# A change to a kernel

A Trainium2 kernel in raw Bass. Each change is traced through the code before it is run; then its result is given, and at the end why.

## The inputs

From the reference program:

~~~python
kernel_name = 'mk_adaln_d1_jaxref_r4_8c4886'
_drawn_inputs = setup_inputs
def setup_inputs(seed: int=0):
    np.random.seed(seed)
    _w = jnp.asarray
    def _L0_attn_setup():
        import jax, jax.numpy as jnp
        import numpy as np
        B, S, D = (4, 512, 256)
        key = jax.random.key(seed)
        k1, k2 = jax.random.split(key)
        x = jax.random.normal(k1, (B, S, D), dtype=jnp.float32)
        W = jax.random.normal(k2, (2 * D, D), dtype=jnp.float32) * 0.02
        return {'x': x, 'W': W}
    _L0_attn_in = _L0_attn_setup()
    def _L0_ffn_setup():
        import jax, jax.numpy as jnp
        import numpy as np
        H = 256
        I = 128
        E = 32
        TOP_K = 6
        N_GROUP = 8
        TOPK_GROUP = 4
        SCALE = 2.5
        N_SHARED = 2
        SI = I * N_SHARED
        B, S = (2, 256)
        key = jax.random.key(seed)
        ks = jax.random.split(key, 8)
        x = jax.random.normal(ks[0], (B, S, H), jnp.float32)
        gate_weight = jax.random.normal(ks[1], (E, H), jnp.float32) * 0.02
        e_score_correction_bias = jax.random.normal(ks[2], (E,), jnp.float32) * 0.01
        experts_gate_up = jax.random.normal(ks[3], (E, 2 * I, H), jnp.float32) * 0.02
        experts_down = jax.random.normal(ks[4], (E, H, I), jnp.float32) * 0.02
        shared_gate_w = jax.random.normal(ks[5], (SI, H), jnp.float32) * 0.02
        shared_up_w = jax.random.normal(ks[6], (SI, H), jnp.float32) * 0.02
        shared_down_w = jax.random.normal(ks[7], (H, SI), jnp.float32) * 0.02
        return {'x': x, 'gate_weight': gate_weight, 'e_score_correction_bias': e_score_correction_bias, 'experts_gate_up': experts_gate_up, 'experts_down': experts_down, 'shared_gate_w': shared_gate_w, 'shared_up_w': shared_up_w, 'shared_down_w': shared_down_w}
    _L0_ffn_in = _L0_ffn_setup()
    _L0_c = _w((lambda *s: np.random.randn(*s).astype(np.float32) * 0.05)(8, 256))
    _L0_wmod = _w((lambda *s: np.random.randn(*s).astype(np.float32) * 0.05)(256, 6 * 256) * 256 ** (-0.5))
    _d = {'L0_attn_x': _L0_attn_in['x'], 'L0_attn_W': _L0_attn_in['W'], 'L0_ffn_gate_weight': _L0_ffn_in['gate_weight'], 'L0_ffn_e_score_correction_bias': _L0_ffn_in['e_score_correction_bias'], 'L0_ffn_experts_gate_up': _L0_ffn_in['experts_gate_up'], 'L0_ffn_experts_down': _L0_ffn_in['experts_down'], 'L0_ffn_shared_gate_w': _L0_ffn_in['shared_gate_w'], 'L0_ffn_shared_up_w': _L0_ffn_in['shared_up_w'], 'L0_ffn_shared_down_w': _L0_ffn_in['shared_down_w'], 'L0_c': _L0_c, 'L0_wmod': _L0_wmod}
    _x0 = _d['L0_attn_x']
    _d['L0_attn_x'] = jax.random.normal(jax.random.fold_in(jax.random.key(seed), 1), (8, 512, 256), dtype=_x0.dtype)
    del _x0
    return _d
def setup_inputs(seed=0):
    import zlib
    import numpy as np
    out = dict(_drawn_inputs(seed))
    spreads = {}
    factors = {'L0_ffn_gate_weight': 8.0,
     'L0_ffn_e_score_correction_bias': 8.0,
     'L0_ffn_experts_gate_up': 8.0,
     'L0_ffn_experts_down': 8.0,
     'L0_ffn_shared_gate_w': 8.0,
     'L0_ffn_shared_up_w': 8.0,
     'L0_ffn_shared_down_w': 8.0}
    for name, (base, spread) in spreads.items():
        noise = np.random.default_rng([zlib.crc32(name.encode()), seed]).standard_normal(out[name].shape)
        drawn = base * np.exp(spread * noise) if base else spread * noise
        out[name] = jnp.asarray(drawn.astype(out[name].dtype))
    for name, factor in factors.items():
        out[name] = (out[name] * factor).astype(out[name].dtype)
    return out
~~~

## The kernel

This version passes the check below. Parts that the changes do not touch are left out, as marked.

~~~python
from contextlib import ExitStack
import concourse.bass as bass
from concourse import mybir
P = 128
ALU = mybir.AluOpType
ACT = mybir.ActivationFunctionType
AX = mybir.AxisListType
F32 = mybir.dt.float32
BF16 = mybir.dt.bfloat16
I32 = mybir.dt.int32
U32 = mybir.dt.uint32
I16 = mybir.dt.int16
LN_EPS = 1e-5
MIN_GATE = 0.25
MASKED = -1e30
NO_VALUE, CHOSEN = -3e38, -2e38
N_GROUP, TOPK_GROUP, TOP_K, ROUTE_SCALE = 8, 4, 6, 2.5
SA, CA, GA, SB, CB, GB = range(6)
RSQRT_SEED = 0x5F3759DF
NEWTON = 3
XG = 8
YT = 8
PE_ROWS = 4
def build_adaln_block(nc, x, wT, gateT, bias, guT, dnT, sguT, sdnT, cT, wmod, out):
    B, S, D = x.shape
    E = gateT.shape[1]
    I = dnT.shape[1]
    SI = sdnT.shape[0]
    KD = D // P
    KI = SI // P
    NT = S // P
    T = B * S
    NM = 6 * D
    EG = E // N_GROUP
    CAP = T + P
    ROWS = E * CAP + P
    DEST, WEIGHT, ROW = D, D + E // 2, D + E // 2 + E
    BLOCKS = T * TOP_K // P + E
    NH = -(-BLOCKS // P)
    SURE = ((B - 1) * S * TOP_K - E * (P - 1)) // P // XG * XG
    SLOTS = 2 * E + 1
    LAST_TABLE = 5
    assert NH == 2 and P <= SURE
    with ExitStack() as ctx:
        def sb(name, shape, dt=F32):
            return ctx.enter_context(nc.sbuf_tensor(name, shape, dt))
        def sem(name):
            return ctx.enter_context(nc.semaphore(name))
        xs = sb("xs", [P, B * NT, D])
# ... lines 50 to 57 left out
        earlier = sb("earlier", [P, P], BF16)
        ones_bf = sb("ones_bf", [P, P], BF16)
        before = sb("before", [P, N_GROUP, N_GROUP])
# ... lines 61 to 69 left out
        wT_s = early(KD * 2 * D).rearrange("p (k n) -> p k n", k=KD)
        normal_x = early(NT * D).rearrange("p (t d) -> p t d", t=NT)
# ... lines 72 to 84 left out
        st = sb("st", [P, 2 * NT, 6])
# ... lines 86 to 91 left out
        rows = [sb(f"rows{p}", [P, NT, ROW]) for p in (0, 1)]
        hT = sb("hT", [P, KD, S])
        KT = sb("KT", [P, KD, S])
        V = sb("V", [P, NT, D])
        h2T = sb("h2T", [P, KD, S])
# ... lines 97 to 100 left out
        sh = sb("sh", [P, KI, S])
# ... lines 102 to 150 left out
        gate_dram = nc.dram_tensor("gate_dram", [2, B, D], F32)
        sorted_dram = nc.dram_tensor("sorted_dram", [ROWS, ROW], F32)
        y_dram = nc.dram_tensor("y_dram", [T * TOP_K, D], F32)
        bank = [ctx.enter_context(nc.psum_tensor(f"bank{i}", [P, 512], F32)) for i in range(8)]
        gate_bank = bank[7]
        modT_bank = [bank[n][:, 0:2 * KD * B].rearrange("p (j k b) -> p j k b", j=2, k=KD) for n in (3, 5)]
        MODT = {SA: 0, CA: 1, SB: 2, CB: 3}
# ... lines 158 to 167 left out
        gates_ready = sem("gates_ready")
        gates_stored = sem("gates_stored")
        ga_loaded = sem("ga_loaded")
        h_returned = sem("h_returned")
        rows_returned = sem("rows_returned")
# ... lines 173 to 179 left out
        attend_steps = sem("attend_steps")
# ... lines 181 to 185 left out
        modT_ready = sem("modT_ready")
# ... lines 187 to 189 left out
        h_ready = sem("h_ready")
        h_turned = sem("h_turned")
        hT_ready = sem("hT_ready")
        kt_mm = sem("kt_mm")
        KT_ready = sem("KT_ready")
# ... lines 195 to 202 left out
        o_scaled = sem("o_scaled")
        x2_ready = sem("x2_ready")
        h2_ready = sem("h2_ready")
# ... lines 206 to 212 left out
        rank_read = sem("rank_read")
# ... lines 214 to 219 left out
        share_gated = sem("share_gated")
        share_added = sem("share_added")
# ... lines 222 to 247 left out
        def apart(eng):
            eng.sem_inc(waits_apart, 1)
        def run_batches(eng, front, attention):
            front(0, 0, 0)
            attention(0, 0, 0, False, True)
            attention(1, 0, 1, True, True)
            with eng.Fori(1, B // 2 - 1) as m:
                attention(2 * m, m, 0, True, True)
                attention(2 * m + 1, m, 1, True, True)
            attention(B - 2, B // 2 - 1, 0, True, True)
            attention(B - 1, B // 2 - 1, 1, True, False)
        def attended_in(i):
            return bank[7 if i < NT - 1 else 5]
        def turned_in(i):
            return bank[6 if i < NT - 1 else 4]
        def first_slot(b):
            return 0 if isinstance(b, int) and b == 0 else NT
        def chain(eng, steps, base):
            done = [0]
            def link(ins):
                done[0] += 1
                ins.then_inc(steps, 1)
                eng.wait_ge(steps, base + done[0])
            link.done = done
            return link
        def run_blocks(eng, stages, skew, begin_turn=None, later=None):
            deep = max(skew)
            def one(r, q, k):
                for stage, s in zip(stages, skew):
                    if isinstance(r, int) and not 0 <= r - s < BLOCKS:
                        continue
                    stage(r - s, q + (k - s) // XG, (k - s) % XG, k - s)
# ... lines 280 to 294 left out
        def tile_of(buf, b, i):
            return buf[:, bass.ds(NT * b + i, 1), :].rearrange("p a d -> p (a d)")
# ... lines 297 to 385 left out
        def _(pool):
# ... lines 387 to 415 left out
            def scatter(b, p, tiles, columns=range(TOP_K)):
                pool.wait_ge(pos_ready, b + 1)
                apart(pool)
                pool.wait_ge(h2_ready, 2 * (b + 1))
                apart(pool)
                for t in tiles:
                    for j in columns:
                        g.indirect_dma_start(
                            out=sorted_dram[:, :], out_offset=bass.IndirectOffsetOnAxis(
                                ap=pos[p][:, t, j:j + 1].bitcast(U32), axis=0),
                            in_=rows[p][:, t, :], in_offset=None).then_inc(scattered[p], 16)
            def add_share(b):
                pool.wait_ge(share_gated, b + 1)
                apart(pool)
                for c in range(NT // 2):
                    two = xs[:, bass.ds(NT * b + 2 * c, 2), :]
                    last = g.tensor_tensor(two, two, sh[:, c, :].rearrange("p (a d) -> p a d", a=2), ALU.add)
                last.then_inc(share_added, 1)
            def front(b, m, p):
                pass
            def attention(b, m, p, late, more):
                if not (isinstance(b, int) and b < 2):
                    scatter(b - 2, p, LATER)
                if late:
                    add_share(b - 1)
                    scatter(b - 1, 1 - p, SOONER)
            SOONER, LATER = range(NT - 1), range(NT - 1, NT)
            run_batches(pool, front, attention)
            scatter(B - 2, B % 2, LATER)
            add_share(B - 1)
            scatter(B - 1, (B - 1) % 2, range(NT // 2))
            def scatter_outputs(i, q, n, at):
                pool.wait_ge(dest_ready, i + 1)
                apart(pool)
                pool.wait_ge(y_ready, i + 1)
                apart(pool)
                g.indirect_dma_start(
# ... lines 453 to 460 left out
        def _(pe):
            mm = nc.tensor.matmul
            def turn_h(b, p):
                pe.wait_ge(front_normal, NT * b + NT)
                if isinstance(b, int) and b == 0:
                    turned_to = [bank[1], bank[4]]
                else:
                    turned_to = bank
                if not (isinstance(b, int) and b < 2):
                    pe.wait_ge(share_gated, b - 1)
                for k in range(KD):
                    for t in range(NT):
                        last = nc.tensor.transpose(turned_to[k][:, P * t:P * (t + 1)], normal_x[:, t, P * k:P * (k + 1)],
                                                   ident[:])
                    last.then_inc(h_turned, 1)
            pe.wait_ge(silu_c_steps, 3)
            def turned_modulation(n):
                for k in range(KD):
                    for kk in range(KD):
                        last = mm(modT_bank[MODT[n] // 2][:, MODT[n] % 2, k, :], wmod_s[:, kk, D * n + P * k:D * n + P * (k + 1)],
                                  silu_c[:, kk, :], start=(kk == 0), stop=(kk == KD - 1))
                return last
# ... lines 483 to 493 left out
            turned_modulation(SB)
            turned_modulation(CB).then_inc(modT_mm, 1)
            pe.wait_ge(w_loaded, 16 * 3)
            def front(b, m, p):
                if not (isinstance(b, int) and b == 0):
                    turn_h(b, p)
                pe.wait_ge(hT_ready, KD * b + KD)
                if not (isinstance(b, int) and b < 2):
                    pe.wait_ge(rank_read, b - 1)
                for c in range(KD):
                    for k in range(KD):
                        last = mm(bank[2 + c][:], wT_s[:, k, P * c:P * (c + 1)], hT[:, k, :],
                                  start=(k == 0), stop=(k == KD - 1))
                    last.then_inc(kt_mm, 1)
                for t in range(NT):
                    if t % 2 == 0:
                        pe.wait_ge(KT_ready, KD * b + t // 2 + 1)
                    for k in range(KD):
                        last = mm(bank[2 + t // 2][:, D * (t % 2):D * (t % 2 + 1)], hT[:, k, P * t:P * (t + 1)],
                                  wT_s[:, k, D:2 * D], start=(k == 0), stop=(k == KD - 1))
                    if t % 2 == 1:
                        last.then_inc(v_mm, 1)
            def back(source, bank_of, tiles):
                for t in tiles:
                    for k in range(KD):
                        at = D * (t % 2) + P * k
                        last = nc.tensor.transpose(bank_of[:, at:at + P], source[:, k, P * t:P * (t + 1)], ident[:])
                return last
            def back_h(b):
                back(hT, bank[6], range(0, 2)).then_inc(h_returned, 1)
                back(hT, bank[1], range(2, 4)).then_inc(h_returned, 1)
            def share(b, c):
                if c == 0:
                    pe.wait_ge(V_ready, 2 * (b + 1) + 2 if not (isinstance(b, int) and b == B - 1) else 2 * B)
                else:
                    pe.wait_ge(share_hidden, KI * b + c)
                for n in range(2):
                    if c == 0 and n == 1:
                        pe.wait_ge(h2_ready, 2 * b + 1)
                        back(h2T, bank[1], range(2, 4)).then_inc(rows_returned, 1)
                    for k in range(KD):
                        last = mm(bank[2 + n][:], sgu_s[:, k, SI * n + P * c:SI * n + P * (c + 1)], h2T[:, k, :],
                                  start=(k == 0), stop=(k == KD - 1))
                last.then_inc(share_mm, 1)
            def share_out(b):
                pe.wait_ge(share_hidden, KI * b + KI)
                pe.wait_ge(h2_ready, 2 * b + 2)
                for t in range(NT):
                    for c in range(KI):
                        last = mm(bank[t // 2][:, D * (t % 2):D * (t % 2 + 1)], sh[:, c, P * t:P * (t + 1)],
                                  sdn_s[:, c, :], start=(c == 0), stop=(c == KI - 1))
                last.then_inc(share_down, 1)
            def rank_of(b):
                pe.wait_ge(share_hidden, KI * b + KI)
                pe.wait_ge(sel_ready, b + 1)
                flat = sel[:].rearrange("p t e -> p (t e)")
                mm(bank[2][:, 0:NT * E], earlier[:], flat, start=True, stop=False, skip_group_check=True)
                for t in range(1, NT):
                    mm(bank[2][:, E * t:E * NT], ones_bf[:], flat[:, 0:E * (NT - t)], start=False, stop=(t == NT - 1),
                       skip_group_check=True)
                for t in range(NT):
                    last = mm(bank[3][:, 0:E], ones_bf[:], sel[:, t, :], start=(t == 0), stop=(t == NT - 1))
                last.then_inc(rank_mm, 1)
            def score(b, i):
                keys = P * (i + 1)
                for k in range(KD):
                    mm(bank[4 + i % 2][:, 0:keys], hT[:, k, P * i:P * (i + 1)], KT[:, k, 0:keys],
                       start=(k == 0), stop=False)
                mm(bank[4 + i % 2][:, P * i:keys], ident_bf[:], causal[:], start=False, stop=True
                   ).then_inc(scored, 1)
            def attention(b, m, p, late, more):
                def turn(i):
                    pe.wait_ge(probs_ready, NT * b + i + 1)
                    for j in range(i + 1):
                        last = nc.tensor.transpose(turned_in(i)[:, P * j:P * (j + 1)], probs[i % 2][:, P * j:P * (j + 1)],
                                                   ident[:])
                    last.then_inc(probs_turned, 1)
                def attend(i):
                    pe.wait_ge(pT_ready, NT * b + i + 1)
                    if i == 0:
                        pe.wait_ge(V_ready, 2 * b + 2)
                        if late:
                            pe.wait_ge(esig_ready, b)
                    elif i < NT - 1:
                        pe.wait_ge(o_scaled, NT * b + i)
                    for j in range(i + 1):
                        last = mm(attended_in(i)[:, 0:D], pT_s[i % 2][:, P * j:P * (j + 1)], V[:, j, :], start=(j == 0),
                                  stop=(j == i))
                    last.then_inc(attended, 1)
                if not late:
                    score(b, 0)
                    pe.wait_ge(modT_ready, 2)
                    score(b, 1)
                    back_h(b)
                    pe.wait_ge(h_ready, 2)
                if late:
                    if isinstance(b, int) and b == 1 or not isinstance(b, int) or b:
# ... lines 591 to 599 left out
                attend(1)
                if late:
                    rank_of(b - 1)
                    share_out(b - 1)
                turn(2)
                turn(3)
                attend(2)
                attend(3)
                if more:
                    front(b + 1, None, 1 - p)
                    score(b + 1, 0)
                    pe.wait_ge(o_scaled, NT * (b + 1))
                    score(b + 1, 1)
                    back_h(b + 1)
                pe.wait_ge(norm2_normal, NT * b + NT)
                if late and not more:
                    pe.wait_ge(share_gated, b)
                for k in range(KD):
                    if more and k == 1:
                        pe.wait_ge(h_ready, 2 * (b + 2))
                    for t in range(NT):
                        last = nc.tensor.transpose(bank[k][:, P * t:P * (t + 1)], normal_x[:, t, P * k:P * (k + 1)],
                                                   ident[:])
                    last.then_inc(h2_turned, 1)
                pe.wait_ge(h2T_ready, KD * b + KD)
                for t in range(NT):
                    for k in range(KD):
                        last = mm(bank[7][:, E * t:E * (t + 1)], h2T[:, k, P * t:P * (t + 1)], gateT_s[:, k, :],
                                  start=(k == 0), stop=(k == KD - 1))
                last.then_inc(logits_mm, 1)
                back(h2T, bank[1], range(0, 2)).then_inc(rows_returned, 1)
            run_batches(pe, front, attention)
            def turn_table(bank_of, columns):
                for c in columns:
                    for j, values in enumerate((table_e, table_r)):
                        at = P * (j * len(columns) + c - columns[0])
                        last = nc.tensor.transpose(bank_of[0:1, at:at + P], values[:, c:c + 1], ident[:])
                last.then_inc(table_turned, 1)
            pe.wait_ge(rank_read, B - 1)
            share(B - 1, 0)
            pe.wait_ge(table_ready, 1)
            turn_table(bank[6], range(NH))
            share(B - 1, 1)
            share_out(B - 1)
            rank_of(B - 1)
            pe.wait_ge(share_gated, B)
            pe.wait_ge(table_loaded, 1)
            pe.wait_ge(down_loaded, 16)
# ... lines 648 to 689 left out
        def _(act):
# ... lines 691 to 698 left out
            def normal_front(b, p):
# ... lines 700 to 707 left out
                normal(b, first_slot(b), front_normal)
            def normal_rows(b, p, m):
                act.wait_ge(stats_ready, b + 2)
                apart(act)
                normal(b, 0, norm2_normal)
            def return_h(b, p):
                if not (isinstance(b, int) and b < 2):
                    act.wait_ge(o_scaled, NT * (b - 1))
                for c, n in enumerate((6, 1)):
                    act.wait_ge(h_returned, 2 * b + c + 1)
                    copy(h[p][:, 2 * c:2 * c + 2, :].rearrange("p a d -> p (a d)"), bank[n][:]).then_inc(h_ready, 1)
            def return_rows(b, p, m, c):
                if c == 0 and not (isinstance(b, int) and b < 2):
                    act.wait_ge(scattered[p], 16 * NT * TOP_K * m)
                act.wait_ge(rows_returned, 2 * b + c + 1)
                copy(rows[p][:, 2 * c:2 * c + 2, 0:D], bank[1][:].rearrange("p (a d) -> p a d", a=2)
                     ).then_inc(h2_ready, 1)
            def modulate(out, source, b, k, scale, offset):
                one = lambda n: modT[:, MODT[n], k, bass.ds(b, 1)]
                return a(out, source, ACT.Identity, bias=one(offset), scale=one(scale))
            def front(b, m, p):
                if isinstance(b, int) and b == 0:
                    act.wait_ge(modT_ready, 1)
                for k in range(KD):
                    act.wait_ge(h_turned, KD * b + k + 1)
                    apart(act)
                    turned = [bank[1], bank[4]][k] if isinstance(b, int) and b == 0 else bank[k]
                    modulate(hT[:, k, :], turned[:], b, k, CA, SA).then_inc(hT_ready, 1)
                for c in range(KD):
                    act.wait_ge(kt_mm, KD * b + c + 1)
                    copy(KT[:, c, :], bank[2 + c][:]).then_inc(KT_ready, 1)
                for c in range(2):
                    act.wait_ge(v_mm, 2 * b + c + 1)
                    copy(V[:, 2 * c:2 * c + 2, :].rearrange("p a d -> p (a d)"), bank[2 + c][:]).then_inc(V_ready, 1)
                return_h(b, p)
                if not (isinstance(b, int) and b == 0):
                    normal_rows(b - 1, 1 - p, m if p == 1 else m - 1)
            def share(b, c):
                act.wait_ge(share_mm, KI * b + c + 1)
                a(th[:], bank[2][:], ACT.Tanh, scale=0.5).then_inc(tanh_ready, 1)
            def attention(b, m, p, late, more):
                def exps(i):
                    keys = P * (i + 1)
                    act.wait_ge(max_ready, NT * b + i + 1)
                    if i >= 2:
                        act.wait_ge(probs_turned, NT * b + i - 1)
                    a(probs[i % 2][:, 0:keys], bank[4 + i % 2][:, 0:keys], ACT.Exp, bias=negmax[:, i:i + 1],
                      accum_out=rowsum[:, i:i + 1]).then_inc(probs_ready, 1)
                def copy_turned(i):
                    act.wait_ge(probs_turned, NT * b + i + 1)
                    if i >= 2:
                        act.wait_ge(attended, NT * b + i - 1)
                    copy(pT_s[i % 2][:, 0:P * (i + 1)], turned_in(i)[:, 0:P * (i + 1)]).then_inc(pT_ready, 1)
                exps(0)
                exps(1)
                if late:
                    return_rows(b - 1, 1 - p, m if p == 1 else m - 1, 1)
                    share(b - 1, 0)
                copy_turned(0)
                exps(2)
                if late:
                    share(b - 1, 1)
                copy_turned(1)
                exps(3)
                if more:
                    normal_front(b + 1, 1 - p)
                copy_turned(2)
                copy_turned(3)
                if more:
                    front(b + 1, m + 1 if p == 1 else m, 1 - p)
                else:
                    normal_rows(b, p, m)
                if isinstance(b, int) and b == 0:
                    act.wait_ge(modT_ready, 2)
                for k in range(KD):
                    act.wait_ge(h2_turned, KD * b + k + 1)
                    apart(act)
                    modulate(h2T[:, k, :], bank[k][:], b, k, CB, SB).then_inc(h2T_ready, 1)
                act.wait_ge(logits_mm, b + 1)
                a(esig[:].rearrange("p t e -> p (t e)"), bank[7][:, 0:NT * E], ACT.Exp, scale=-1.0
                  ).then_inc(esig_ready, 1)
                return_rows(b, p, m, 0)
            normal_front(0, 0)
            run_batches(act, front, attention)
            return_rows(B - 1, (B - 1) % 2, (B - 1) // 2, 1)
            share(B - 1, 0)
            share(B - 1, 1)
            def copy_rows(i, q, n, at):
                act.wait_ge(xg_turned, i + 1)
                if not (isinstance(i, int) and i < 2):
                    act.wait_ge(gu_mm, i - 1)
                copy(xgT[n % 2], bank[n % 2][:, 0:D]).then_inc(xgT_ready, 1)
# ... lines 800 to 816 left out
        def _(dve):
# ... lines 818 to 821 left out
            link(v.reciprocal(sig_c[:], sig_c[:]))
            v.tensor_tensor(silu_c[:], sig_c[:], cT_s[:], ALU.mult).then_inc(silu_c_steps, 1)
            dve.wait_ge(consts_ready, 1)
            STAT_STEPS = 5 + 3 * NEWTON
            def statistics(k, elements):
                n = NT * len(elements)
                link = chain(dve, stat_steps, STAT_STEPS * k)
                for t in range(NT):
                    last = v.bn_stats(st[:, t, :], tile_of(xs, elements[0], t))
                link(last)
                apart(dve)
                if len(elements) > 1:
                    dve.wait_ge(sums_ahead, k + 1)
                    apart(dve)
                for t in range(n):
                    last = v.bn_aggr(mv[:, t, :], st[:, t, :])
                link(last)
                y, var = rs_y[:, 0:n], rs_v[:, 0:n]
                link(v.tensor_scalar(var, mv[:, 0:n, 1], LN_EPS, None, ALU.add))
                link(v.tensor_scalar(rs_i[:, 0:n], var.bitcast(I32), 1, None, ALU.logical_shift_right))
                link(v.tensor_scalar(y.bitcast(I32), rs_i[:, 0:n], -1.0, float(RSQRT_SEED), ALU.mult, ALU.add))
                for step in range(NEWTON):
                    link(v.tensor_tensor(rs_a[:, 0:n], y, y, ALU.mult))
                    link(v.scalar_tensor_tensor(out=rs_b[:, 0:n], in0=rs_a[:, 0:n], scalar=-0.5, in1=var,
                                                op0=ALU.mult, op1=ALU.mult))
                    link(v.scalar_tensor_tensor(out=y, in0=rs_b[:, 0:n], scalar=1.5, in1=y,
                                                op0=ALU.add, op1=ALU.mult))
                assert link.done[0] == STAT_STEPS, link.done
                v.scalar_tensor_tensor(out=shift[:, 0:n], in0=mv[:, 0:n, 0], scalar=-1.0, in1=y, op0=ALU.mult,
                                       op1=ALU.mult).then_inc(stats_ready, 1)
            def sum_ahead(b):
                for t in range(NT):
                    last = v.bn_stats(st[:, NT + t, :], tile_of(xs, b, t))
                last.then_inc(sums_ahead, 1)
            def turned_modulation(half):
                dve.wait_ge(modT_mm, half + 1)
                v.tensor_copy(modT[:, 2 * half], modT_bank[half][:, 0])
                v.tensor_scalar(modT[:, 2 * half + 1], modT_bank[half][:, 1], 1.0, None, ALU.add
                                ).then_inc(modT_ready, 1)
            def front(b, m, p):
                turned_modulation(1)
                link = chain(dve, gate_steps, 0)
                dve.wait_ge(gate_mm, 1)
                link(v.tensor_scalar(sign, gate_bank[0:B, :], 0.0, 2.0, ALU.is_ge, ALU.mult))
                link(v.scalar_tensor_tensor(out=gates, in0=sign, scalar=1.0, in1=gate_bank[0:B, :], op0=ALU.subtract,
                                            op1=ALU.mult))
                link(v.tensor_scalar(gates, gates, MIN_GATE, None, ALU.max))
                v.scalar_tensor_tensor(out=gates, in0=sign, scalar=1.0, in1=gates, op0=ALU.subtract, op1=ALU.mult
                                       ).then_inc(gates_ready, 1)
            CHOOSE = 9
# ... lines 872 to 895 left out
            SELECT = 4
# ... lines 897 to 911 left out
            def read_ranks(b):
                dve.wait_ge(rank_mm, b + 1)
                v.tensor_tensor(sfc[:], bank[2][:, 0:NT * E].rearrange("p (t e) -> p t e", t=NT),
                                base[:].rearrange("p (a e) -> p a e", a=1).to_broadcast([P, NT, E]), ALU.add
                                ).then_inc(rank_steps, 1)
                dve.wait_ge(rank_steps, b + 1)
                v.tensor_tensor(base[:], base[:], bank[3][:, 0:E], ALU.add).then_inc(rank_read, 1)
            PLACE = 6
            def place(b, p):
                link = chain(dve, place_steps, PLACE * b)
                flat = lambda tile: tile[:].rearrange("p t e -> p (t e)")
                per_token = lambda tile: tile[:].rearrange("p (t a) -> p t a", a=1).to_broadcast([P, NT, E])
                v.tensor_tensor_scan(flat(chosen_so_far), flat(sel), flat(sel), 0.0, ALU.add, ALU.max)
                v.scalar_tensor_tensor(out=place_of[:], in0=sfc[:], scalar=1.0, in1=sel[:], op0=ALU.add, op1=ALU.mult)
                link(v.tensor_tensor(weight[:], sel[:], scores[:], ALU.mult))
                link(v.tensor_reduce(tsum[:], weight[:], AX.X, ALU.add))
                link(v.tensor_scalar(tsum[:], tsum[:], 1e-20, None, ALU.add))
                v.tensor_tensor(rows[p][:, :, DEST:WEIGHT].bitcast(I16), chosen_so_far[:], per_token(dest0), ALU.add)
                apart(dve)
                for t in range(NT):
                    last = v.max(p8[:, t, :], place_of[:, t, :])
                link(last)
                link(v.reciprocal(tsum[:], tsum[:]))
                link(v.scalar_tensor_tensor(out=rows[p][:, :, WEIGHT:ROW], in0=weight[:], scalar=ROUTE_SCALE,
                                            in1=per_token(tsum), op0=ALU.mult, op1=ALU.mult))
                assert link.done[0] == PLACE, link.done
                v.tensor_scalar(dest0[:], dest0[:], float(S * TOP_K), None, ALU.add)
                v.tensor_scalar(pos[p][:], p8[:, :, 0:TOP_K], -1.0, None, ALU.add).then_inc(pos_ready, 1)
            def share(b, c):
                dve.wait_ge(tanh_ready, KI * b + c + 1)
                if c == 0 and not (isinstance(b, int) and b == 0):
                    dve.wait_ge(share_added, b)
                    apart(dve)
                v.scalar_tensor_tensor(out=th[:], in0=th[:], scalar=1.0, in1=bank[2][:], op0=ALU.add, op1=ALU.mult
                                       ).then_inc(share_steps, 1)
                dve.wait_ge(share_steps, KI * b + c + 1)
                v.scalar_tensor_tensor(out=sh[:, c, :], in0=th[:], scalar=0.5, in1=bank[3][:], op0=ALU.mult,
                                       op1=ALU.mult).then_inc(share_hidden, 1)
            def gate_share(b):
                dve.wait_ge(share_down, b + 1)
                gb = tile_of(gb_all, 0, b).rearrange("p (a d) -> p a d", a=1).to_broadcast([P, 2, D])
                halves = [sh[:, c, :].rearrange("p (a d) -> p a d", a=2) for c in range(NT // 2)]
                for c in range(NT // 2):
                    last = v.tensor_tensor(halves[c], bank[c][:].rearrange("p (a d) -> p a d", a=2), gb, ALU.mult)
                last.then_inc(share_gated, 1)
            def attention(b, m, p, late, more):
                def row_max(b, i):
                    dve.wait_ge(scored, NT * b + i + 1)
                    v.tensor_reduce(negmax[:, i:i + 1], bank[4 + i % 2][:, 0:P * (i + 1)], AX.X, ALU.max, negate=True
                                    ).then_inc(max_ready, 1)
                steps = chain(dve, attend_steps, 2 * NT * b)
                def output(i):
                    if i % 2 == 0:
                        dve.wait_ge(h_ready, 2 * b + i // 2 + 1)
                        apart(dve)
                    dve.wait_ge(attended, NT * b + i + 1)
                    steps(v.reciprocal(rinv[:, i:i + 1], rowsum[:, i:i + 1]))
                    v.scalar_tensor_tensor(out=t1, in0=attended_in(i)[:, 0:D], scalar=rinv[:, i:i + 1], in1=h[p][:, i, :],
                                           op0=ALU.mult, op1=ALU.add).then_inc(o_scaled, 1)
                    dve.wait_ge(o_scaled, NT * b + i + 1)
                    steps(v.tensor_tensor(t2[i % 2], t1, tile_of(ga_all, 0, b), ALU.mult))
                    v.tensor_tensor(tile_of(xs, b, i), tile_of(xs, b, i), t2[i % 2], ALU.add).then_inc(x2_ready, 1)
                if late:
                    choose_groups(b - 1)
                    share(b - 1, 0)
                    choose_experts(b - 1, 1 - p)
                else:
                    row_max(b, 0)
                    row_max(b, 1)
                row_max(b, 2)
                if isinstance(b, int) and b == 0:
                    dve.wait_ge(ga_loaded, 16)
                    apart(dve)
                output(0)
                if late:
                    share(b - 1, 1)
                row_max(b, 3)
                output(1)
                if late:
                    read_ranks(b - 1)
                if late:
                    gate_share(b - 1)
                output(2)
                if not (isinstance(b, int) and (b == 0 or b >= B - 2)):
                    sum_ahead(b + 2)
                output(3)
                if isinstance(b, int) and b == 0:
                    dve.wait_ge(gb_loaded, 16)
                    apart(dve)
                    dve.wait_ge(x_rest_loaded, 16 * (B - 2))
                    apart(dve)
                    sum_ahead(2)
                dve.wait_ge(x2_ready, NT * b + NT)
                apart(dve)
                dve.wait_ge(front_normal, NT * (b + 2) if more else NT * B)
                apart(dve)
                if late:
                    dve.wait_ge(norm2_normal, NT * b)
                    apart(dve)
                statistics(b + 1, [b] if isinstance(b, int) and b >= B - 2 else [b, b + 2])
                if more:
                    row_max(b + 1, 0)
                    row_max(b + 1, 1)
                if late:
                    place(b - 1, 1 - p)
            for q in (0, 1):
                dve.wait_ge(x_loaded[q], 16)
                apart(dve)
            sum_ahead(1)
# ... lines 1021 to 1024 left out
            def blocks_of_experts(rounding, out):
                table_link(v.tensor_tensor(rows_of[:], base[:], area[:], ALU.subtract))
                table_link(v.tensor_scalar(blocks_i[:], rows_of[:], float(rounding), None, ALU.add))
                table_link(v.tensor_scalar(blocks_i[:], blocks_i[:], P.bit_length() - 1, None,
                                           ALU.logical_shift_right))
                table_link(v.tensor_copy(out[:], blocks_i[:]))
# ... lines 1031 to 1071 left out
            read_ranks(B - 1)
            dve.wait_ge(rank_read, B)
            v.tensor_copy(base_i[:], base[:]).then_inc(base_ready, 1)
            gate_share(B - 1)
            place(B - 1, (B - 1) % 2)
            blocks_of_experts(P - 1, blocks_f)
            table_link(v.tensor_tensor(rest[:], blocks_f[:], full[:], ALU.subtract))
            running_sum(rest[:], cum[:, E:2 * E])
            table_link(v.tensor_tensor(cum_ex[:], cum[:, E:2 * E], rest[:], ALU.subtract))
# ... lines 1081 to 1134 left out
def kernel(**inputs):
# ... lines 1136 to 1150 left out
    args = [nc.dram_tensor(k, a.shape, mb.dt.from_np(a.dtype), kind="ExternalInput").ap() for k, a in arrays.items()]
    out = nc.dram_tensor("out", f["L0_attn_x"].shape, mb.dt.float32, kind="ExternalOutput").ap()
# ... lines 1153 to 1156 left out
~~~

## The check

Each version is built for the chip and then run in the instruction-level simulator with its race detector on. The run must end, and the outputs must be finite and agree with the reference within bounds. A version can fail by a data race, a semaphore race, a deadlock, NaN or inf, wrong values, a read of memory that it has not written, or a refusal by the build. The simulator fills memory that was never written with NaN and refuses most reads of bytes that still belong to an earlier tile. The race detector takes semaphore waits and drains, with what follows from them, as order. Queue order serves between TensorE's matmuls and transposes, except in the row-tile case below; on another engine it does not order a compute instruction's write after an earlier compute instruction's read, whatever the distance. It also counts as data races, when nothing orders them, two engines on one PSUM bank and 32-partition quadrant, reads included; two matmuls from different row tiles of one tiling mode into one bank and quadrant; and two Pool instructions in which different Q7 cores both read or both write the same 16 partitions, the cores being counted from each operand's start partition. A wait on an engine's compute instruction covers its earlier compute instructions. Most reads of SBUF or PSUM bytes last written under another tensor's name are refused, padding included.

## Change 1, to the kernel above

~~~diff
--- before.py
+++ after.py
@@ -424,25 +424,16 @@
                             out=sorted_dram[:, :], out_offset=bass.IndirectOffsetOnAxis(
                                 ap=pos[p][:, t, j:j + 1].bitcast(U32), axis=0),
                             in_=rows[p][:, t, :], in_offset=None).then_inc(scattered[p], 16)
-            def add_share(b):
-                pool.wait_ge(share_gated, b + 1)
-                apart(pool)
-                for c in range(NT // 2):
-                    two = xs[:, bass.ds(NT * b + 2 * c, 2), :]
-                    last = g.tensor_tensor(two, two, sh[:, c, :].rearrange("p (a d) -> p a d", a=2), ALU.add)
-                last.then_inc(share_added, 1)
             def front(b, m, p):
                 pass
             def attention(b, m, p, late, more):
                 if not (isinstance(b, int) and b < 2):
                     scatter(b - 2, p, LATER)
                 if late:
-                    add_share(b - 1)
                     scatter(b - 1, 1 - p, SOONER)
             SOONER, LATER = range(NT - 1), range(NT - 1, NT)
             run_batches(pool, front, attention)
             scatter(B - 2, B % 2, LATER)
-            add_share(B - 1)
             scatter(B - 1, (B - 1) % 2, range(NT // 2))
             def scatter_outputs(i, q, n, at):
                 pool.wait_ge(dest_ready, i + 1)
@@ -462,15 +453,11 @@
             mm = nc.tensor.matmul
             def turn_h(b, p):
                 pe.wait_ge(front_normal, NT * b + NT)
-                if isinstance(b, int) and b == 0:
-                    turned_to = [bank[1], bank[4]]
-                else:
-                    turned_to = bank
                 if not (isinstance(b, int) and b < 2):
-                    pe.wait_ge(share_gated, b - 1)
+                    pe.wait_ge(h2_ready, 2 * (b - 1))
                 for k in range(KD):
                     for t in range(NT):
-                        last = nc.tensor.transpose(turned_to[k][:, P * t:P * (t + 1)], normal_x[:, t, P * k:P * (k + 1)],
+                        last = nc.tensor.transpose(bank[k][:, P * t:P * (t + 1)], normal_x[:, t, P * k:P * (k + 1)],
                                                    ident[:])
                     last.then_inc(h_turned, 1)
             pe.wait_ge(silu_c_steps, 3)
@@ -494,25 +481,25 @@
             turned_modulation(SB)
             turned_modulation(CB).then_inc(modT_mm, 1)
             pe.wait_ge(w_loaded, 16 * 3)
-            def front(b, m, p):
-                if not (isinstance(b, int) and b == 0):
-                    turn_h(b, p)
+            def keys(b):
                 pe.wait_ge(hT_ready, KD * b + KD)
-                if not (isinstance(b, int) and b < 2):
-                    pe.wait_ge(rank_read, b - 1)
                 for c in range(KD):
                     for k in range(KD):
-                        last = mm(bank[2 + c][:], wT_s[:, k, P * c:P * (c + 1)], hT[:, k, :],
+                        last = mm(bank[c][:], wT_s[:, k, P * c:P * (c + 1)], hT[:, k, :],
                                   start=(k == 0), stop=(k == KD - 1))
                     last.then_inc(kt_mm, 1)
+            def values(b):
+                if not (isinstance(b, int) and b < 2):
+                    pe.wait_ge(share_gated, b - 1)
                 for t in range(NT):
-                    if t % 2 == 0:
-                        pe.wait_ge(KT_ready, KD * b + t // 2 + 1)
                     for k in range(KD):
                         last = mm(bank[2 + t // 2][:, D * (t % 2):D * (t % 2 + 1)], hT[:, k, P * t:P * (t + 1)],
                                   wT_s[:, k, D:2 * D], start=(k == 0), stop=(k == KD - 1))
                     if t % 2 == 1:
                         last.then_inc(v_mm, 1)
+            def front(b, m, p):
+                keys(b)
+                values(b)
             def back(source, bank_of, tiles):
                 for t in tiles:
                     for k in range(KD):
@@ -521,26 +508,26 @@
                 return last
             def back_h(b):
                 back(hT, bank[6], range(0, 2)).then_inc(h_returned, 1)
-                back(hT, bank[1], range(2, 4)).then_inc(h_returned, 1)
+                back(hT, bank[7], range(2, 4)).then_inc(h_returned, 1)
+            def back_rows(b):
+                back(h2T, bank[0], range(0, 2)).then_inc(rows_returned, 1)
+                back(h2T, bank[1], range(2, 4)).then_inc(rows_returned, 1)
             def share(b, c):
                 if c == 0:
                     pe.wait_ge(V_ready, 2 * (b + 1) + 2 if not (isinstance(b, int) and b == B - 1) else 2 * B)
                 else:
                     pe.wait_ge(share_hidden, KI * b + c)
                 for n in range(2):
-                    if c == 0 and n == 1:
-                        pe.wait_ge(h2_ready, 2 * b + 1)
-                        back(h2T, bank[1], range(2, 4)).then_inc(rows_returned, 1)
                     for k in range(KD):
                         last = mm(bank[2 + n][:], sgu_s[:, k, SI * n + P * c:SI * n + P * (c + 1)], h2T[:, k, :],
                                   start=(k == 0), stop=(k == KD - 1))
                 last.then_inc(share_mm, 1)
             def share_out(b):
                 pe.wait_ge(share_hidden, KI * b + KI)
-                pe.wait_ge(h2_ready, 2 * b + 2)
+                pe.wait_ge(rank_read, b + 1)
                 for t in range(NT):
                     for c in range(KI):
-                        last = mm(bank[t // 2][:, D * (t % 2):D * (t % 2 + 1)], sh[:, c, P * t:P * (t + 1)],
+                        last = mm(bank[2 + t // 2][:, D * (t % 2):D * (t % 2 + 1)], sh[:, c, P * t:P * (t + 1)],
                                   sdn_s[:, c, :], start=(c == 0), stop=(c == KI - 1))
                 last.then_inc(share_down, 1)
             def rank_of(b):
@@ -581,9 +568,11 @@
                                   stop=(j == i))
                     last.then_inc(attended, 1)
                 if not late:
+                    pe.wait_ge(KT_ready, KD)
                     score(b, 0)
                     pe.wait_ge(modT_ready, 2)
                     score(b, 1)
+                    pe.wait_ge(gates_ready, 1)
                     back_h(b)
                     pe.wait_ge(h_ready, 2)
                 if late:
@@ -600,34 +589,37 @@
                 attend(1)
                 if late:
                     rank_of(b - 1)
-                    share_out(b - 1)
                 turn(2)
                 turn(3)
                 attend(2)
                 attend(3)
                 if more:
-                    front(b + 1, None, 1 - p)
+                    turn_h(b + 1, 1 - p)
+                if late:
+                    share_out(b - 1)
+                if more:
+                    keys(b + 1)
+                    pe.wait_ge(o_scaled, NT * (b + 1))
+                    back_h(b + 1)
+                    pe.wait_ge(KT_ready, KD * (b + 2))
                     score(b + 1, 0)
-                    pe.wait_ge(o_scaled, NT * (b + 1))
                     score(b + 1, 1)
-                    back_h(b + 1)
                 pe.wait_ge(norm2_normal, NT * b + NT)
-                if late and not more:
-                    pe.wait_ge(share_gated, b)
                 for k in range(KD):
-                    if more and k == 1:
-                        pe.wait_ge(h_ready, 2 * (b + 2))
                     for t in range(NT):
                         last = nc.tensor.transpose(bank[k][:, P * t:P * (t + 1)], normal_x[:, t, P * k:P * (k + 1)],
                                                    ident[:])
                     last.then_inc(h2_turned, 1)
+                if more:
+                    values(b + 1)
+                    pe.wait_ge(h_ready, 2 * (b + 2))
                 pe.wait_ge(h2T_ready, KD * b + KD)
                 for t in range(NT):
                     for k in range(KD):
                         last = mm(bank[7][:, E * t:E * (t + 1)], h2T[:, k, P * t:P * (t + 1)], gateT_s[:, k, :],
                                   start=(k == 0), stop=(k == KD - 1))
                 last.then_inc(logits_mm, 1)
-                back(h2T, bank[1], range(0, 2)).then_inc(rows_returned, 1)
+                back_rows(b)
             run_batches(pe, front, attention)
             def turn_table(bank_of, columns):
                 for c in columns:
@@ -635,13 +627,13 @@
                         at = P * (j * len(columns) + c - columns[0])
                         last = nc.tensor.transpose(bank_of[0:1, at:at + P], values[:, c:c + 1], ident[:])
                 last.then_inc(table_turned, 1)
-            pe.wait_ge(rank_read, B - 1)
+            pe.wait_ge(share_gated, B - 1)
             share(B - 1, 0)
             pe.wait_ge(table_ready, 1)
             turn_table(bank[6], range(NH))
             share(B - 1, 1)
+            rank_of(B - 1)
             share_out(B - 1)
-            rank_of(B - 1)
             pe.wait_ge(share_gated, B)
             pe.wait_ge(table_loaded, 1)
             pe.wait_ge(down_loaded, 16)
@@ -713,35 +705,36 @@
             def return_h(b, p):
                 if not (isinstance(b, int) and b < 2):
                     act.wait_ge(o_scaled, NT * (b - 1))
-                for c, n in enumerate((6, 1)):
+                for c, n in enumerate((6, 7)):
                     act.wait_ge(h_returned, 2 * b + c + 1)
                     copy(h[p][:, 2 * c:2 * c + 2, :].rearrange("p a d -> p (a d)"), bank[n][:]).then_inc(h_ready, 1)
-            def return_rows(b, p, m, c):
-                if c == 0 and not (isinstance(b, int) and b < 2):
+            def return_rows(b, p, m):
+                if not (isinstance(b, int) and b < 2):
                     act.wait_ge(scattered[p], 16 * NT * TOP_K * m)
-                act.wait_ge(rows_returned, 2 * b + c + 1)
-                copy(rows[p][:, 2 * c:2 * c + 2, 0:D], bank[1][:].rearrange("p (a d) -> p a d", a=2)
-                     ).then_inc(h2_ready, 1)
+                for c in range(2):
+                    act.wait_ge(rows_returned, 2 * b + c + 1)
+                    copy(rows[p][:, 2 * c:2 * c + 2, 0:D], bank[c][:].rearrange("p (a d) -> p a d", a=2)
+                         ).then_inc(h2_ready, 1)
             def modulate(out, source, b, k, scale, offset):
                 one = lambda n: modT[:, MODT[n], k, bass.ds(b, 1)]
                 return a(out, source, ACT.Identity, bias=one(offset), scale=one(scale))
-            def front(b, m, p):
-                if isinstance(b, int) and b == 0:
-                    act.wait_ge(modT_ready, 1)
+            def copy_keys(b):
                 for k in range(KD):
                     act.wait_ge(h_turned, KD * b + k + 1)
                     apart(act)
-                    turned = [bank[1], bank[4]][k] if isinstance(b, int) and b == 0 else bank[k]
-                    modulate(hT[:, k, :], turned[:], b, k, CA, SA).then_inc(hT_ready, 1)
+                    modulate(hT[:, k, :], bank[k][:], b, k, CA, SA).then_inc(hT_ready, 1)
                 for c in range(KD):
                     act.wait_ge(kt_mm, KD * b + c + 1)
-                    copy(KT[:, c, :], bank[2 + c][:]).then_inc(KT_ready, 1)
+                    copy(KT[:, c, :], bank[c][:]).then_inc(KT_ready, 1)
+            def copy_values(b):
                 for c in range(2):
                     act.wait_ge(v_mm, 2 * b + c + 1)
                     copy(V[:, 2 * c:2 * c + 2, :].rearrange("p a d -> p (a d)"), bank[2 + c][:]).then_inc(V_ready, 1)
+            def front(b, m, p):
+                act.wait_ge(modT_ready, 1)
+                copy_keys(b)
+                copy_values(b)
                 return_h(b, p)
-                if not (isinstance(b, int) and b == 0):
-                    normal_rows(b - 1, 1 - p, m if p == 1 else m - 1)
             def share(b, c):
                 act.wait_ge(share_mm, KI * b + c + 1)
                 a(th[:], bank[2][:], ACT.Tanh, scale=0.5).then_inc(tanh_ready, 1)
@@ -761,7 +754,6 @@
                 exps(0)
                 exps(1)
                 if late:
-                    return_rows(b - 1, 1 - p, m if p == 1 else m - 1, 1)
                     share(b - 1, 0)
                 copy_turned(0)
                 exps(2)
@@ -774,22 +766,23 @@
                 copy_turned(2)
                 copy_turned(3)
                 if more:
-                    front(b + 1, m + 1 if p == 1 else m, 1 - p)
-                else:
-                    normal_rows(b, p, m)
+                    copy_keys(b + 1)
+                    return_h(b + 1, 1 - p)
+                normal_rows(b, p, m)
                 if isinstance(b, int) and b == 0:
                     act.wait_ge(modT_ready, 2)
                 for k in range(KD):
                     act.wait_ge(h2_turned, KD * b + k + 1)
                     apart(act)
                     modulate(h2T[:, k, :], bank[k][:], b, k, CB, SB).then_inc(h2T_ready, 1)
+                if more:
+                    copy_values(b + 1)
                 act.wait_ge(logits_mm, b + 1)
                 a(esig[:].rearrange("p t e -> p (t e)"), bank[7][:, 0:NT * E], ACT.Exp, scale=-1.0
                   ).then_inc(esig_ready, 1)
-                return_rows(b, p, m, 0)
+                return_rows(b, p, m)
             normal_front(0, 0)
             run_batches(act, front, attention)
-            return_rows(B - 1, (B - 1) % 2, (B - 1) // 2, 1)
             share(B - 1, 0)
             share(B - 1, 1)
             def copy_rows(i, q, n, at):
@@ -823,12 +816,14 @@
             v.tensor_tensor(silu_c[:], sig_c[:], cT_s[:], ALU.mult).then_inc(silu_c_steps, 1)
             dve.wait_ge(consts_ready, 1)
             STAT_STEPS = 5 + 3 * NEWTON
-            def statistics(k, elements):
+            def sums(b, tiles):
+                for t in tiles:
+                    last = v.bn_stats(st[:, t, :], tile_of(xs, b, t))
+                return last
+            def statistics(k, elements, tiles=range(NT)):
                 n = NT * len(elements)
                 link = chain(dve, stat_steps, STAT_STEPS * k)
-                for t in range(NT):
-                    last = v.bn_stats(st[:, t, :], tile_of(xs, elements[0], t))
-                link(last)
+                link(sums(elements[0], tiles))
                 apart(dve)
                 if len(elements) > 1:
                     dve.wait_ge(sums_ahead, k + 1)
@@ -952,8 +947,15 @@
                 gb = tile_of(gb_all, 0, b).rearrange("p (a d) -> p a d", a=1).to_broadcast([P, 2, D])
                 halves = [sh[:, c, :].rearrange("p (a d) -> p a d", a=2) for c in range(NT // 2)]
                 for c in range(NT // 2):
-                    last = v.tensor_tensor(halves[c], bank[c][:].rearrange("p (a d) -> p a d", a=2), gb, ALU.mult)
+                    last = v.tensor_tensor(halves[c], bank[2 + c][:].rearrange("p (a d) -> p a d", a=2), gb, ALU.mult)
                 last.then_inc(share_gated, 1)
+            def add_share(b):
+                dve.wait_ge(share_gated, b + 1)
+                apart(dve)
+                for c in range(NT // 2):
+                    two = xs[:, bass.ds(NT * b + 2 * c, 2), :]
+                    last = v.tensor_tensor(two, two, sh[:, c, :].rearrange("p (a d) -> p a d", a=2), ALU.add)
+                last.then_inc(share_added, 1)
             def attention(b, m, p, late, more):
                 def row_max(b, i):
                     dve.wait_ge(scored, NT * b + i + 1)
@@ -989,11 +991,12 @@
                 output(1)
                 if late:
                     read_ranks(b - 1)
-                if late:
-                    gate_share(b - 1)
-                output(2)
                 if not (isinstance(b, int) and (b == 0 or b >= B - 2)):
                     sum_ahead(b + 2)
+                output(2)
+                dve.wait_ge(x2_ready, NT * b + 2)
+                apart(dve)
+                sums(b, range(0, 2))
                 output(3)
                 if isinstance(b, int) and b == 0:
                     dve.wait_ge(gb_loaded, 16)
@@ -1008,12 +1011,15 @@
                 if late:
                     dve.wait_ge(norm2_normal, NT * b)
                     apart(dve)
-                statistics(b + 1, [b] if isinstance(b, int) and b >= B - 2 else [b, b + 2])
+                statistics(b + 1, [b] if isinstance(b, int) and b >= B - 2 else [b, b + 2], range(2, NT))
+                if late:
+                    gate_share(b - 1)
                 if more:
                     row_max(b + 1, 0)
                     row_max(b + 1, 1)
                 if late:
                     place(b - 1, 1 - p)
+                    add_share(b - 1)
             for q in (0, 1):
                 dve.wait_ge(x_loaded[q], 16)
                 apart(dve)
@@ -1074,6 +1080,7 @@
             v.tensor_copy(base_i[:], base[:]).then_inc(base_ready, 1)
             gate_share(B - 1)
             place(B - 1, (B - 1) % 2)
+            add_share(B - 1)
             blocks_of_experts(P - 1, blocks_f)
             table_link(v.tensor_tensor(rest[:], blocks_f[:], full[:], ALU.subtract))
             running_sum(rest[:], cum[:, E:2 * E])
~~~

### Trace

1. Hunks, in order.
- Pool: `add_share` and its calls go. This drops waits on `share_gated` and the writes to `xs`.
- PE `turn_h`: always uses banks 0 and 1, with a wait on `h2_ready`.
- PE `front`: split into `keys` (banks 0, 1) and `values` (banks 2, 3, wait `share_gated`).
- PE `back_h`: banks 6 and 7. `back_rows`: banks 0 and 1. `share_out`: banks 2 and 3, wait `rank_read`.
- PE `attention`: new waits on `KT_ready` and `gates_ready`; `share_out`, `keys`, `back_h`, `score` and `values` reordered.
- PE tail: `share_gated` wait; `rank_of` before `share_out`.
- ACT: `return_h`, `return_rows`, `copy_keys`, `copy_values` and `normal_rows` follow the same split.
- DVE: `sums` takes tiles; tiles 0 and 1 are summed early; `sum_ahead` is earlier; `gate_share` is later and on banks 2, 3; `add_share` is new.

2. Start, b=0. The call of `turn_h(0, ...)` is in left-out lines, as is `gate`. ACT reads banks 0 and 1 and increments `hT_ready` to 2. `keys(0)` waits for 2 before overwriting them. Bank 3 also held the modulation, read by DVE. ACT's `act.wait_ge(modT_ready, 1)` precedes `hT_ready`, so `values(0)` is ordered after that read. Bank 4 no longer holds turned h. Bank 5 is guarded by `pe.wait_ge(modT_ready, 2)` before `score(b, 1)`.

3. Does `back_h(0)` overwrite gates in bank 7? DVE's last gate instruction increments `gates_ready`, and completion covers its earlier reads of `gate_bank`. PE waits `gates_ready, 1`. DVE's `front` asks PE only for `modT_mm` and `gate_mm`. The CB increment is printed before `front`, and `gate_mm` comes from left-out lines. The printed lines give no cycle.

4. Banks 0 and 1, middle trip b=3. `turn_h(4)` waits `h2_ready` 6, the count after `return_rows(2)`, so both copies have finished. ACT reads the turned h, and `hT_ready` 10 lets `keys(4)` write. `KT_ready` 10 is awaited before the scores and the norm2 transposes. ACT reads these, and `h2T_ready` 8 admits `back_rows(3)`. Every change of owner has a wait. For b=0, `turn_h(1)` has no `h2_ready` wait, but PE has already passed `KT_ready` 2.

5. The last trip, b=7, has no `turn_h`. Can the transposes overwrite `return_rows(6)` copies? PE waits `norm2_normal` 32. ACT produces it after those copies in its own stream, and a wait on an engine's compute instruction covers its earlier compute instructions. Closed. After the loop, `return_rows(7)` precedes tanh on ACT, and `share_hidden` carries that to PE before the block phase reuses banks 0 and 1.

6. Banks 2 and 3, b=3. `share(2, 0)` needs `V_ready` 8, after the copies of V(3). The two share chunks are separated by `share_hidden`. `rank_of(2)` waits `share_hidden` 6. DVE reads ranks in bank 2, waits `rank_steps`, then reads bank 3 and raises `rank_read` to 3. `share_out(2)` waits for exactly 3. `gate_share(2)` reads both banks and raises `share_gated` to 3. `values(4)` waits for b-1 = 3. For `values(1)`, `attend(0)` already waited `V_ready` 2. In the tail, `share_gated` 7 precedes `share(7, 0)`. Closed.

7. Banks 4 to 7. `back_h(4)` writes 6 and 7 after `o_scaled` 16, so DVE has read all attended outputs. Bank 6 was read by `copy_turned(2)`, covered by the `pT_ready` wait in `attend`. Old logits in bank 7 were read before `esig_ready`, awaited in `attend(0)`. Logits(3) follow `h_ready` 10, after ACT copied banks 6 and 7. The next turned probabilities are later still. The scores in banks 4 and 5 follow the attended and turned reads.

8. SBUF reuse. `copy_keys(4)` overwrites hT after `h_turned`, which is behind all matmuls using hT(3). `copy_values(4)` writes V after `v_mm`, behind `attend(3)`. hT(4) stays until `values(4)` and `back_h(4)` finish, since its next overwrite waits the next `h_turned`. h2T(3) is written after `h2_turned`, behind share(2). `normal_rows(3)` writes `normal_x` after ACT's `h_turned` waits in `copy_keys(4)`. `return_h(4)` waits `o_scaled` 12, covering the older reader of h[0].

9. Deadlock test, b=3. PE: rank_of(2), attends, turn_h(4), share_out(2), keys(4), back_h(4), scores, then `norm2_normal` 16. ACT: normal_front(4), turned copies, copy_keys(4), return_h(4), then normal_rows(3). DVE: read_ranks(2), outputs, statistics(4), gate_share(2), row maxima. `statistics(4)` needs `front_normal` 20 and `norm2_normal` 12, both earlier than `normal_rows(3)`. `gate_share(2)` needs share_out(2), which needs only earlier DVE work. PE's later `values(4)` needs `share_gated` 3, which DVE reaches without any norm2 transpose. ACT reads the norm2 transposes before waiting `v_mm`, matching PE. No cycle appears.

10. Early statistics. Does `sums(b, range(0, 2))` overwrite st while it is still read? `statistics(b)` linked its `bn_aggr` to a `stat_steps` wait in the previous attention. The inputs are covered by `x2_ready, NT * b + 2`. The later `link(sums(...))` completes tiles 2 and 3 and covers the earlier 0 and 1. The initial call, in left-out lines, has a default covering all four. Slots 4 to 7 and their `sums_ahead` count remain unchanged: at b=3 the count becomes 5, which `statistics(4)` awaits.

11. `add_share(2)` on DVE in attention(3). Its sh inputs wait `share_gated` 3. ACT's norm2 reader of xs(2) is covered by the `norm2_normal` 12 wait before statistics. Earlier DVE writers and readers of xs(2) are behind waited links. The next `share(3, 0)` waits `share_added` 3, produced by this call. At the tail `share(7, 0)` needs 7, reached in attention(7), and the last add makes 8. Both inputs start at partition 0 in SBUF, legal on this engine. The Trainium skill's vector engine page warns that its drain does not protect a same-engine read after write; the explicit waits do.

12. Pool without `share_gated`. Scatter still waits `pos_ready` and `h2_ready`. In the tail, `place(7)` follows `gate_share(7)` on DVE, so `pos_ready` 8 carries at least the old knowledge of that share. Is rows reuse safe? `return_rows(4)` waits `scattered[0]` 16·24·2, exactly batches 0 and 2. `place(4)` writes the same rows after `tanh_ready` from ACT behind that wait. Consumers of the final xs (`add_x`) are left out. `blocks_of_experts` puts linked waits after the last add.

13. Tail order: `rank_of(7)` then `share_out(7)`. DVE does `read_ranks(B - 1)`, then `gate_share(B - 1)`, matching. The `keys` name in `score` is local to that function, and `values` in `turn_table` likewise, so neither hides the new functions.

14. No printed line shows a fault. The riskiest new access is `values` overwriting banks 2 and 3 after the delayed gate read, closed by `pe.wait_ge(share_gated, b - 1)`. The remaining risk is bank 0 at the start and the final xs readers, in left-out lines. The forecast is a pass.

Verdict before the run: it passes the check (chance of passing: 84 in 100).

### Result

The version passed the check. It also gave the right result on a Trainium2 chip.

## Why change 1 passed

A near version failed with a data race:

~~~text
PsumBankConflict: PSUM bank conflict (core 0): PE WRITE(bank7) and the earlier DVE READ(bank7) both use PSUM bank 7, partitions 0-31, and nothing orders them: the earlier instruction is DVE instruction #54 and engine PE is only synchronized with DVE instructions through #50.
[cut]
~~~

From that version to this one:

~~~diff
--- before.py
+++ after.py
@@ -600,8 +600,8 @@
                 if more:
                     keys(b + 1)
+                    pe.wait_ge(o_scaled, NT * (b + 1))
                     back_h(b + 1)
                     pe.wait_ge(KT_ready, KD * (b + 2))
                     score(b + 1, 0)
-                    pe.wait_ge(o_scaled, NT * (b + 1))
                     score(b + 1, 1)
                 pe.wait_ge(norm2_normal, NT * b + NT)
@@ -628,5 +628,5 @@
                         last = nc.tensor.transpose(bank_of[0:1, at:at + P], values[:, c:c + 1], ident[:])
                 last.then_inc(table_turned, 1)
-            pe.wait_ge(rank_read, B - 1)
+            pe.wait_ge(share_gated, B - 1)
             share(B - 1, 0)
             pe.wait_ge(table_ready, 1)
~~~

The easiest place to break is bank 7, which the change gives to `back_h`. In the same attention, `attended_in(i)` is bank 7 for i = 0, 1, 2 and bank 5 for i = 3. `attend(2)` waits only for `o_scaled` NT·b+2, and `attend(3)` has no such wait. PE can therefore reach `back_h(b + 1)` while DVE's `output(2)` still reads bank 7.

This version puts `pe.wait_ge(o_scaled, NT * (b + 1))` before `back_h(b + 1)`, so all four outputs have been read. For b=3 the value is 16. The same wait covers bank 5 before `score(b + 1, 1)`.

The near version had that wait after `back_h(b + 1)` and `score(b + 1, 0)`. It also waited for `rank_read` instead of `share_gated` before the tail's `share(B - 1, 0)`; that line guards banks 2 and 3, not the bank 7 of the message. Its message reports a PE write against a DVE read of bank 7, with PE synchronized only through DVE #50 and the read at #54. The message names no source line; the pair is likely `back_h(b + 1)` into bank 7 and `output(2)`.

In the kernel before the change `back_h` used banks 6 and 1, and it stood after `score(b + 1, 1)`, so the wait before that score already preceded it. The rule that two engines on one bank and quadrant must be ordered, reads included, is in the message and in the Trainium skill's PSUM page. The collision of the near version on a chip is not run.

The trace in hindsight. The forecast was right. Step 7 decided it: "back_h(4) writes 6 and 7 after o_scaled 16" is the very order the near version lacked, and NT·(3+1) is 16. Step 14 picked `values` and `share_gated` as the riskiest access, while the near run failed at bank 7. Steps 2, 3, 10 and 12 rested partly on left-out lines: the first `turn_h`, `gate`, the initial sums and the readers of the final `xs`. The simulator pass settles those doubts for the checker, and the right result on the chip shows no harm in that run.

To carry over. When a PSUM bank is handed to a new writer, find the last reader of its old contents on another engine and check that the writer's wait for that reader stands before the first write, not merely before a later write to another bank.
